# A change to a kernel

A Trainium2 kernel in raw Bass. Each change is traced through the code before it is run; then its result is given, and at the end why.

## The inputs

From the reference program:

~~~python
kernel_name = 'mk_cond_resid_d4_seqx_r4_1e3813'
~~~

The reference program's inputs, by name, type and shape:

~~~text
x: float32 [16, 256, 256]
cond_1024: float32 [16, 256]
L0_cond_Wx: float32 [256, 256]
L0_cond_Wh: float32 [256, 256]
L0_cond_b: float32 [256]
L1_cond_Wx: float32 [256, 1024]
L1_cond_Wh: float32 [256, 1024]
L1_cond_b: float32 [1024]
L2_cond_gate_w: float32 [768, 4]
L2_cond_gate_b: float32 [4]
L2_cond_time_w: float32 [256, 8]
L2_cond_time_b: float32 [8]
L2_cond_ew1: float32 [4, 256, 1024]
L2_cond_eb1: float32 [4, 1024]
L2_cond_ew2: float32 [4, 1024, 256]
L2_cond_eb2: float32 [4, 256]
L2_cond_sw1: float32 [256, 1024]
L2_cond_sb1: float32 [1024]
L2_cond_sw2: float32 [1024, 256]
L2_cond_sb2: float32 [256]
L3_cond_base_up: float32 [256, 256]
L3_cond_base_down: float32 [256, 256]
L3_cond_ln_gamma: float32 [256]
L3_cond_ln_beta: float32 [256]
L3_cond_W1: float32 [256, 256]
L3_cond_bias1: float32 [256]
L3_cond_W2: float32 [256, 8192]
L3_cond_bias2: float32 [8192]
~~~

## The kernel

This version passes the check below. Parts that the changes do not touch are left out, as marked.

~~~python
from contextlib import ExitStack
import concourse.bass as bass
import numpy as np
from concourse import mybir
F32 = mybir.dt.float32
F16 = mybir.dt.float16
I32 = mybir.dt.int32
ALU = mybir.AluOpType
ACT = mybir.ActivationFunctionType
AX_X = mybir.AxisListType.X
P = 128
B, T, D = 16, 256, 256
C = D // P
U = 16
# ... lines 15 to 24 left out
HI, LO = 0, 1
# ... lines 26 to 35 left out
def build_program(nc, a, out, scratch):
    ctx = ExitStack()
    with ctx:
        def sb(name, shape, dt):
            return ctx.enter_context(nc.sbuf_tensor(name, shape, dt))
        def sem(name):
            return ctx.enter_context(nc.semaphore(name))
# ... lines 43 to 47 left out
        seq = sb("seq", [P, 12288], F16)
        LW = seq[:, 0:8192].rearrange("p (h w c n) -> p h w c n", h=2, w=2, c=C)
        RW = seq[:, 8192:10240].rearrange("p (h w c n) -> p h w c n", h=2, w=2, c=C)
        stage = [sb(f"stage{i}", [P, 2048], F32) for i in range(2)]
        brow = WE[0:64, 2 * SHARED].rearrange("p h n -> p (h n)")
        bias_rows = brow[:, 0:2 * 5 * D].bitcast(F32)
        bias_hi = brow[:, 10 * D:15 * D]
        before_sw2 = WE[:, 2 * SHARED + 1].rearrange("p h n -> p (h n)").bitcast(F32)
        rnn_raw = before_sw2[:, 0:2 * C * D].rearrange("p (w c n) -> p w c n", w=2, c=C)
        AW1 = before_sw2[:, 2 * C * D:3 * C * D].rearrange("p (c n) -> p c n", c=C)
        bias_pad = sb("bias_pad", [P, 5 * D], F16)
# ... lines 59 to 62 left out
        XR = seq[:, 10240:11264].rearrange("p (h c t b) -> p h c t b", h=2, c=C, t=U)
        XS = seq[:, 11264:12288].rearrange("p (g h c t b) -> p g h c t b", g=2, h=2, c=C, t=G)
# ... lines 65 to 99 left out
        cond = sb("cond", [B, D], F32)
# ... lines 101 to 103 left out
        gamma, beta = lnwb[:, 0:D], lnwb[:, D:2 * D]
# ... lines 105 to 109 left out
        rows = sb("rows", [P, 2, Q * C, R, LOW_D], F16)
        bank = [ctx.enter_context(nc.psum_tensor(f"bank{i}", [P, 512], F32)) for i in range(8)]
        FIG, OB = bank[0:2], bank[2:4]
        RB, HB, YB = bank[4], bank[5:7], bank[7]
        low_bank = HB[0][:, 256:256 + LOW_N]
        x_bank = [bank[0:4], [*bank[5:8], bank[1]]]
        mid_bank = [bank[0:2], bank[6:8]]
        place = [0]
        def late(*shape):
            n = int(np.prod(shape))
            place[0] += n
            flat = seq[:, 2 * (place[0] - n):2 * place[0]].bitcast(F32)
            names = ["i", "j", "k", "l"][:len(shape)]
            return flat.rearrange(f"p ({' '.join(names)}) -> p {' '.join(names)}", **dict(zip(names, shape)))
        lg, pr, rank, w_be = [late(E, B) for _ in range(4)]
        g1, g2 = late(B), late(B)
        before = late(E, E, B)
        oh, oh_s = late(2, E, B), late(2, E, B)
        wmask = late(E, 3, B)
        wprod = late(2, E, 3, B)
        wslot = late(2, 3, B)
        tmp_bm, b1sel = late(2, B, M), late(2, B, M)
        tmp_y = late(C, 3 * B)
        ybias = late(C, 3, B)
        idx_f = late(2, B)
        xhl_flat = XHL[:].rearrange("p h c b t -> p (h c b t)")
        xin = xhl_flat.bitcast(F32).rearrange("p (s b d) -> p s b d", s=2, b=B)
        w2_in = stage[1].rearrange("p (c n) -> p c n", c=C)
        dead = stage[0]
# ... lines 139 to 149 stand in the diff
            ld_x0 ld_x1 ld_x2 ld_x3 ld_x4 ld_x5 ld_x6 ld_x7
            ld_updown ld_low0 ld_low1 ld_low2 ld_low3 st_scratch st_out0 st_out1
            a_whi v_wlo g_const v_const pe_x a_x v_x
            pe_cond v_cond a_cond v_gate pe_gate a_gate v_xr v_x2p v_sum
            a_xr p_xr pe_rx pe_r a_rh  p_rlo p_x1 p_x1h p_x1l
            ld_gate_bias p_gate_bias a_fig_seed a_o_seed pe_fig pe_o a_fig v_ig v_c2 a_tc v_hh v_h2 v_hl v_x2
            pe_h a_g v_gh v_gl pe_d v_y
            pe_mod v_seg v_oh v_wm v_idx v_ln a_ln v_own p_b1 p_bias pe_w2 v_low a_low v_lowlo ld_bias2
            pe_ad v_ad v_x3 pe_e0 pe_e1 v_e0 v_e1 a_e0 a_e1 v_w0 v_w1 a_x3 p_x3
            pe_id pe_mid a_mid v_mid pe_out a_out""".split()
        s = {n: sem(n) for n in names}
        block = ctx.enter_context(nc.Block())
        PIECE = 256
        N_RNN, N_LSTM, N_MATRIX = 1, 16, 8
        LSTM_SPLIT = N_RNN + N_LSTM
        SHARED_SPLIT = LSTM_SPLIT + 2 * N_MATRIX
        ALL_SPLIT = SHARED_SPLIT + 2 * E * N_MATRIX
        def rnn_piece():
            flat = lambda t: t.rearrange("p w c n -> p (w c n)")
            return flat(rnn_raw), S_RNN, flat(RW[:, HI]), flat(RW[:, LO])
        def lstm_piece(i):
            w, c, gate = i // 8, i // 4 % 2, i % 4
            scale = (S_LSTM, S_LSTM / 2)[w] * (2 if gate == 3 else 1)
            at = slice(gate * D, (gate + 1) * D)
            return (stage[w][:, (i % 8) * PIECE:(i % 8 + 1) * PIECE], scale, LW[:, HI, w, c, at], LW[:, LO, w, c, at])
        def shared_piece(i):
            w, at = i // N_MATRIX, slice(i % N_MATRIX * PIECE, (i % N_MATRIX + 1) * PIECE)
            j = 2 * SHARED + w
            return stage[w][:, at], (S_W1, S_W2)[w], WE[:, j, HI, at], WE[:, j, LO, at]
        def expert_piece(j, i):
            at = slice(i * PIECE, (i + 1) * PIECE)
            part_ = lambda h: WE[:, bass.ds(j, 1), h, at].rearrange("p o n -> p (o n)")
            return stage[0][:, at], S_W1, part_(HI), part_(LO)
# ... lines 183 to 190 left out
        def small_tables(engine):
# ... lines 192 to 199 left out
            assert len(small) == N_SMALL
            for dst, src in small:
                engine.dma_start(dst, src).then_inc(s["ld_small"], 16)
        def adapter_steps(engine, step):
            first, turns = 3, 2
            for b in range(first):
                step(b, b, b > 0, True, True, True)
            for i in range(turns):
                for k in range(4):
                    step(i * 4 + (first + k), (first + k) % 4, True, True, True, True)
            for b in range(first + 4 * turns, B + 1):
                step(b, b % 4, True, b < B, b + 1 < B, b + 2 < B)
        @block.sync
        def _(sp):
            with nc.allow_non_contiguous_dma(reason="small tables, once"):
# ... lines 215 to 225 left out
                for row in (0, 32):
                    sp.dma_start(bias_rows[row:row + 1, 0:4 * D],
                                 a["L1_cond_b"].rearrange("(a n) -> a n", a=1)).then_inc(s["ld_bias"], 16)
                    sp.dma_start(bias_rows[row:row + 1, 4 * D:5 * D],
# ... lines 230 to 245 left out
                for j in range(2 * E):
                    def load_expert():
                        sp.wait_ge(s["v_wlo"], SHARED_SPLIT + j * N_MATRIX if j else LSTM_SPLIT + N_MATRIX)
                        src = a[("L2_cond_ew1", "L2_cond_ew2")[j % 2]][j // 2]
                        sp.dma_start(stage[0][:, :].rearrange("p (c n) -> p c n", c=(C, M)[j % 2]), wide(src)
# ... lines 251 to 257 left out
                    for t in range(4):
                        at = j * 1024 + t * LOW_N
                        sp.dma_start(low_bias[32 * t:32 * t + 32, :],
                                     a["L3_cond_bias2"][at:at + LOW_N].partition_broadcast(2 * B)
# ... lines 262 to 267 left out
                for dst, name in ((down, "L3_cond_base_down"), (up, "L3_cond_base_up")):
# ... lines 269 to 271 left out
                for g in range(Q * C):
                    for place, h in enumerate((HI, LO, HI) if g // C in LEFT else (HI, HI, LO)):
                        for t in range(4):
                            at = g % C * P + t * LOW_D
                            dst = scratch[place, :, g // C, at:at + LOW_D].rearrange("(b r) d -> b r d", r=R)
# ... lines 277 to 285 left out
            def step(b, r, prev, this, next1, next2):
                if not isinstance(b, int) or b + 4 < B:
# ... lines 288 to 297 left out
        def _(pool):
# ... lines 299 to 306 left out
            def rnn_step(blk, r):
# ... lines 308 to 313 left out
                nc.gpsimd.tensor_tensor(RH[:, slot, LO], rf[:, slot], RH[:, slot, HI], ALU.subtract
                                        ).then_inc(s["p_rlo"], 1)
                nc.gpsimd.tensor_tensor(x1, x, h, ALU.add).then_inc(s["p_x1"], 1)
                xs = XS[:, (r // G) % 2]
                nc.gpsimd.tensor_tensor(xs[:, HI, :, r % G, :],
                                        X[:, :, :, bass.ds(blk * U + r, 1)].rearrange("p c b o -> p c (b o)"),
                                        rf[:, slot], ALU.add).then_inc(s["p_x1h"], 1)
                pool.wait_ge(s["p_x1"], 2 * n + 1)
                pool.wait_ge(s["p_x1h"], n + 1)
                nc.gpsimd.tensor_tensor(xs[:, LO, :, r % G, :], x1s[:, slot], xs[:, HI, :, r % G, :],
                                        ALU.subtract).then_inc(s["p_x1l"], 1)
                nc.gpsimd.tensor_copy(x, x1).then_inc(s["p_x1"], 1)
            pool.wait_ge(s["a_xr"], 1)
            nc.gpsimd.tensor_tensor(XR[:, LO, 0], X[:, 0, :, 0:U].rearrange("p b t -> p t b"),
                                    XR[:, HI, 0], ALU.subtract).then_inc(s["p_xr"], 1)
# ... lines 329 to 342 left out
            for e in range(E):
# ... lines 344 to 348 left out
                if e:
                    TT(b1sel, b1sel, tmp_bm, ALU.add).then_inc(s["p_b1"], 1)
# ... lines 351 to 355 left out
            for e in range(E):
# ... lines 357 to 362 left out
                TT(flat, flat, more, ALU.add).then_inc(s["p_bias"], 1)
# ... lines 364 to 366 left out
            for b in range(B):
                for seg, (lo, hi_) in enumerate(SEGMENTS):
                    x = X[:, :, bass.ds(b, 1), lo:hi_].rearrange("p c o t -> p c (o t)")
                    y = ybias[:, :, seg, bass.ds(b, 1)].to_broadcast([P, C, hi_ - lo])
                    TT(x, x, y, ALU.add).then_inc(s["p_bias"], 1)
# ... lines 372 to 374 left out
            def x3_lo(b, slot):
                pool.wait_ge(s["a_x3"], b + 1)
                x = X[:, :, bass.ds(b, 1), :].rearrange("p c o t -> p c (o t)")
                TT(X3[:, slot, LO], x, X3[:, slot, HI], ALU.subtract).then_inc(s["p_x3"], 1)
# ... lines 379 to 382 left out
        def _(act):
            act.sem_inc(s["a_g"], M)
            with nc.allow_non_contiguous_dma(reason="small tables, once"):
                for dst, src in ((gamma[:, :], a["L3_cond_ln_gamma"].partition_broadcast(B)),
# ... lines 387 to 389 left out
                    act.dma_start(dst, src).then_inc(s["ld_first"], 16)
            act.wait_ge(s["v_ln"], 1)
            nc.scalar.activation(st[:, 1:2], st[:, 3:4], ACT.Sqrt).then_inc(s["a_ln"], 1)
            def weight_hi(piece):
                view, scale, hi, _lo = piece
                nc.scalar.activation(hi, view, ACT.Copy, scale=scale).then_inc(s["a_whi"], 1)
            def x_first_half(i):
                act.wait_ge(s["pe_x"], i + 1)
                nc.scalar.activation(x_tiles(0, i), bank[i % 4][:, :].rearrange("p (b t) -> p b t", b=4), ACT.Copy
# ... lines 399 to 402 left out
            nc.scalar.activation(XR[:, HI, 0], X[:, 0, :, 0:U].rearrange("p b t -> p t b"), ACT.Copy
# ... lines 404 to 406 left out
            for m in range(C):
# ... lines 408 to 410 left out
                hid = bank[4][:, 64 + m * B:64 + (m + 1) * B].rearrange("p (o b) -> p o b", o=1).to_broadcast([P, 2, B])
# ... lines 412 to 417 left out
            def rnn_step(blk, r):
# ... lines 419 to 421 left out
                if not isinstance(n, int) or n >= 2:
# ... lines 423 to 439 left out
            def seed(n_read, bank_, tiles, steps, done):
# ... lines 441 to 443 left out
                nc.scalar.activation(bank_[:, 0:n].rearrange("p (m t) -> p m t", t=steps * B),
                                     gate_bias[:, tiles].rearrange("p (m o) -> p m o", o=1).to_broadcast(
                                         [P, tiles.stop - tiles.start, steps * B]), ACT.Copy).then_inc(s[done], 1)
# ... lines 447 to 451 left out
            def x_hi(blk, c):
                act.wait_ge(s["pe_rx"], blk)
                nc.scalar.activation(XR[:, HI, c], X[:, c, :, blk * U:(blk + 1) * U].rearrange("p b t -> p t b"),
                                     ACT.Copy).then_inc(s["a_xr"], 1)
# ... lines 456 to 478 left out
            def block_steps(it, first, last, matrix=False):
                for u in range(U):
# ... lines 481 to 485 left out
                    if not first:
# ... lines 487 to 491 left out
                    for i in SHARED_PIECES[u] if first else ():
# ... lines 493 to 495 left out
                            act.wait_ge(s["v_const"], 6)
                        weight_hi(shared_piece(i))
                    if matrix and u == HI_WINDOW:
                        low_hi(it - 1)
                    if matrix and u in EXPERT_WINDOWS:
                        i = EXPERT_WINDOWS.index(u)
                        if i == 0:
                            act.wait_ge(s["ld_stage0"], it * 16 + 32)
                        weight_hi(expert_piece(it - 1, i))
            def low_hi(g):
                act.wait_ge(s["v_low"], g + 1)
                nc.scalar.activation(rows[:, HI, bass.ds(g, 1)].rearrange("p o r d -> p d (o r)"),
                                     low_f[:].rearrange("p (d r) -> p d r", r=R), ACT.Copy, scale=S_LOW
                                     ).then_inc(s["a_low"], 1)
            block_steps(0, True, False)
            for it in range(1, 2 * E + 1):
                block_steps(it, False, False, matrix=True)
            for it in range(2 * E + 1, NB - 1):
                block_steps(it, False, False)
            block_steps(NB - 1, False, True)
            for m in range(M):
                shared_gelu(NB * M + m, m)
                if m == 1:
                    act.wait_ge(s["v_gate"], 3)
                    nc.scalar.activation(pr, lg, ACT.Exp).then_inc(s["a_gate"], 1)
                    nc.scalar.preload_act_table_set(GELU_TANH_SET)
            act.wait_ge(s["p_b1"], 2 * E - 1)
            def x3_hi(b, slot):
                if not isinstance(b, int) or b >= 4:
# ... lines 525 to 530 stand in the diff
                    slot, m = j // M, j % M
# ... lines 532 to 537 stand in the diff
            for b in range(2):
# ... lines 539 to 549 stand in the diff
                    x3_hi(b + 2, (r + 2) % 4)
                if this:
                    for m in range(C):
                        act.wait_ge(s["pe_mid"], b * 2 + m + 1)
                        if m == 0 and (not isinstance(b, int) or b >= 2):
                            act.wait_ge(s["v_mid"], b * 2 - 2)
                        nc.scalar.activation(mid[:, slot, m, :], mid_bank[slot][m][:, 0:256], ACT.Gelu,
                                             scale=1 / S_AD).then_inc(s["a_mid"], 1)
                if next2:
                    weff_hi(0, b + 2, slot, False)
                if prev:
                    for tt in range(2):
                        act.wait_ge(s["pe_out"], b * 2 + (tt - 1))
                        if tt == 0 and (not isinstance(b, int) or b >= 3):
                            act.wait_ge(s[f"st_out{1 - slot}"], in_slot(b - 3, 1 - slot))
                        nc.scalar.activation(y4[:, 1 - slot, tt, :], bank[2 + tt][:, 0:256], ACT.Copy, scale=1 / S_AD
# ... lines 566 to 573 stand in the diff
            dve.sem_inc(s["v_gl"], M)
            dve.sem_inc(s["v_y"], 1)
            dve.sem_inc(s["v_x3"], 6)
            own = [0]
            def free(ins):
                own[0] += 1
                ins.then_inc(s["v_own"], 1)
            def link(ins):
                free(ins)
                dve.wait_ge(s["v_own"], own[0])
            V = nc.vector
            def weight_lo(n, piece):
                view, scale, hi, lo = piece
                dve.wait_ge(s["a_whi"], n + 1)
                V.scalar_tensor_tensor(lo, view, scale, hi, ALU.mult, ALU.subtract).then_inc(s["v_wlo"], 1)
            def x_out(half, i):
                dve.wait_ge(s["pe_x"], half * 8 + i + 1)
                V.tensor_copy(x_tiles(half, i), x_bank[half][i % 4][:, :].rearrange("p (b t) -> p b t", b=4)
                              ).then_inc(s["v_x"], 1)
            V.memset(bias_pad[:], 0.0).then_inc(s["v_const"], 1)
            V.memset(ones_pad[:], 1.0).then_inc(s["v_const"], 1)
            V.memset(ones_e[:, :], 1.0).then_inc(s["v_const"], 1)
            V.memset(c2[:], 0.0).then_inc(s["v_const"], 1)
            dve.wait_ge(s["ld_cond"], 16)
            link(V.reduce_sum(st[:, 0:1], cond[:, :], AX_X))
            link(V.tensor_scalar(st[:, 1:2], st[:, 0:1], 1.0 / D, None, ALU.mult))
            link(V.tensor_scalar(ln[:, :], cond[:, :], st[:, 1:2], None, ALU.subtract))
            link(V.tensor_tensor(sq[:, :], ln[:, :], ln[:, :], ALU.mult))
            link(V.reduce_sum(st[:, 2:3], sq[:, :], AX_X))
            V.tensor_scalar(st[:, 3:4], st[:, 2:3], 1.0 / D, 1e-5, ALU.mult, ALU.add).then_inc(s["v_ln"], 1)
# ... lines 604 to 606 left out
            V.tensor_copy(condT[:].rearrange("p c b -> p (c b)"), bank[4][:, 0:C * B]).then_inc(s["v_cond"], 1)
# ... lines 608 to 612 left out
            link(V.tensor_tensor(lasth(RH, LO), flat, lasth(RH, HI), ALU.subtract))
            link(V.tensor_copy(lasth(LH, HI), cond2[:]))
            V.tensor_tensor(lasth(LH, LO), cond2[:], lasth(LH, HI), ALU.subtract).then_inc(s["v_cond"], 1)
# ... lines 616 to 619 left out
            V.tensor_tensor(ln[:, :], ln[:, :], beta[:, :], ALU.add).then_inc(s["v_ln"], 1)
# ... lines 621 to 623 left out
            V.tensor_copy(lnT[:].rearrange("p c b -> p (c b)"), bank[4][:, C * B:2 * C * B]).then_inc(s["v_cond"], 1)
            dve.wait_ge(s["ld_bias"], 64)
            dve.wait_ge(s["v_const"], 4)
            def bias_parts(lo, hi_, scale):
                link(V.tensor_scalar(bias_hi[:, lo:hi_], bias_rows[:, lo:hi_], scale, None, ALU.mult))
                link(V.tensor_copy(bias_pad[0:1, lo:hi_], bias_hi[0:1, lo:hi_]))
                link(V.scalar_tensor_tensor(bias_pad[32:33, lo:hi_], bias_rows[32:33, lo:hi_], scale,
                                            bias_hi[32:33, lo:hi_], ALU.mult, ALU.subtract))
            xcb = X[:].rearrange("p c b t -> p (c b) t")
            xhl = XHL[:].rearrange("p h c b t -> p h (c b) t")
            def x_lo(blk, c):
                dve.wait_ge(s["a_xr"], 2 * blk + c)
                V.tensor_tensor(XR[:, LO, c], X[:, c, :, blk * U:(blk + 1) * U].rearrange("p b t -> p t b"),
                                XR[:, HI, c], ALU.subtract).then_inc(s["v_xr"], 1)
            def split_x2(blk, piece):
                at = bass.ds(blk * U, U)
                if piece == 0:
                    dve.wait_ge(s["v_x2"], blk * U + U)
                    V.tensor_copy(xhl[:, HI, :, at], xcb[:, :, at]).then_inc(s["v_x2p"], 1)
                elif piece == 1:
                    dve.wait_ge(s["v_x2p"], blk * 2 + 1)
                    V.tensor_tensor(xhl[:, LO, :, at], xcb[:, :, at], xhl[:, HI, :, at], ALU.subtract
                                    ).then_inc(s["v_x2p"], 1)
                else:
                    half = slice((piece - 2) * B, (piece - 1) * B)
                    V.reduce_sum(blocksum[:, half, bass.ds(blk, 1)], xcb[:, half, at], AX_X).then_inc(s["v_sum"], 1)
            def split_last(part_):
                lo, hi_, at = ((0, 12, 0), (12, U, 2))[part_]
# ... lines 652 to 654 left out
                dve.wait_ge(s["v_x2p"], (NB - 1) * 2 + at + 1)
                V.tensor_tensor(xhl[:, LO, :, t], xcb[:, :, t], xhl[:, HI, :, t], ALU.subtract
                                ).then_inc(s["v_x2p"], 1)
            def add_y(blk):
                dve.wait_ge(s["pe_d"], blk * M + 2 * M)
                at = bass.ds(blk * U, U)
                V.scalar_tensor_tensor(xcb[:, :, at], YB[:, :].rearrange("p (a t) -> p a t", t=U), 1 / S_W2,
                                       xcb[:, :, at], ALU.mult, ALU.add).then_inc(s["v_y"], 1)
            def shared_lo(tile, m):
                dve.wait_ge(s["a_g"], tile + 1)
                V.tensor_tensor(GH[:, m % 4, LO], gel[:, m % 2], GH[:, m % 4, HI], ALU.subtract
                                ).then_inc(s["v_gl"], 1)
            def split_g(tile, m):
# ... lines 668 to 671 left out
                V.tensor_tensor(GH[:, m % 4, LO], gel[:, m % 2], GH[:, m % 4, HI], ALU.subtract
                                ).then_inc(s["v_gl"], 1)
            def lstm_step(blk, u):
# ... lines 675 to 677 left out
                hl = LH[:, slot, LO].rearrange("p c b -> p (c b)")
# ... lines 679 to 683 left out
                V.scalar_tensor_tensor(fc[:], tf, 1.0, c2[:], ALU.add, ALU.mult)
                V.scalar_tensor_tensor(ig[:], ti, 1.0, tg, ALU.add, ALU.mult).then_inc(s["v_ig"], 1)
                dve.wait_ge(s["v_ig"], n + 1)
                V.scalar_tensor_tensor(c2[:], fc[:], 0.5, ig[:], ALU.mult, ALU.add).then_inc(s["v_c2"], 1)
                dve.wait_ge(s["a_tc"], n + 1)
                V.scalar_tensor_tensor(hh, to[:], 1.0, tc[:], ALU.add, ALU.mult).then_inc(s["v_hh"], 1)
                if not isinstance(n, int) or n > 0:
                    dve.wait_ge(s["v_x2"], n)
                V.scalar_tensor_tensor(h2[:], to[:], 1.0, tc[:], ALU.add, ALU.mult).then_inc(s["v_h2"], 1)
                dve.wait_ge(s["v_h2"], n + 1)
                V.tensor_tensor(hl, h2[:], hh, ALU.subtract).then_inc(s["v_hl"], 1)
                dve.wait_ge(s["p_x1"], n * 2 + 2)
                V.scalar_tensor_tensor(x, h2[:], 0.5, x, ALU.mult, ALU.add).then_inc(s["v_x2"], 1)
            dve.wait_ge(s["v_x"], 4)
            V.tensor_copy(XR[:, HI, 1], X[:, 1, :, 0:U].rearrange("p b t -> p t b")).then_inc(s["v_xr"], 1)
            bias_parts(4 * D, 5 * D, S_RNN)
            dve.sem_inc(s["v_const"], 1)
            dve.wait_ge(s["v_xr"], 1)
            V.tensor_tensor(XR[:, LO, 1], X[:, 1, :, 0:U].rearrange("p b t -> p t b"),
                            XR[:, HI, 1], ALU.subtract).then_inc(s["v_xr"], 1)
            weight_lo(0, rnn_piece())
            bias_parts(0, 3 * D, S_LSTM)
            bias_parts(3 * D, 4 * D, 2 * S_LSTM)
# ... lines 707 to 728 left out
            def seg_sums2():
                dve.wait_ge(s["v_own"], own[0])
                link(V.tensor_tensor(part[:, 0], part[:, 0], part[:, 1], ALU.add))
                link(V.tensor_tensor(segsum[:, 0:2], segsum[:, 0:2], part[:, 0, 0:2], ALU.add))
                link(V.tensor_tensor(segsum[:, 1:3], segsum[:, 1:3], part[:, 0, 2:4], ALU.add))
            def means():
                tail = segsum[:, 2:3, :].to_broadcast([P, 2, C * B])
                link(V.tensor_tensor(gate_in[:, 1:3], segsum[:, 0:2], tail, ALU.add))
                link(V.tensor_tensor(gate_in[:, 0], gate_in[:, 1], segsum[:, 1], ALU.add))
# ... lines 738 to 742 left out
            def silu_cond():
                dve.wait_ge(s["a_cond"], 3)
                link(V.scalar_tensor_tensor(silu[:], tcond[:], 1.0, cond2[:], ALU.add, ALU.mult))
                V.tensor_scalar(silu[:], silu[:], 0.25, None, ALU.mult).then_inc(s["v_seg"], 1)
            def last_weights():
                link(V.tensor_scalar(gate_last[:], gate_w[:, 0:C], 1.0 / counts[0], None, ALU.mult))
                for k in (1, 2):
                    link(V.scalar_tensor_tensor(gate_last[:], gate_w[:, C * k:C * k + C], 1.0 / counts[k], gate_last[:],
                                                ALU.mult, ALU.add))
            def modulation():
                dve.wait_ge(s["pe_mod"], 1)
                free(V.tensor_scalar(scale_e[:, :], z_e[:, B:2 * B], time_b[:, 0:1], 1.0, ALU.add, ALU.add))
                free(V.tensor_scalar(shift_e[:, :], z_e[:, 2 * B:3 * B], time_b[:, 1:2], None, ALU.add))
# ... lines 756 to 759 left out
            extras = {2: seg_sums, 3: lambda: cut_sums(HI), 4: lambda: cut_sums(LO), 5: seg_sums2, 7: means,
                      8: means2, 9: modulation, 10: last_weights, 1: silu_cond}
            def add_bias(g):
                dve.wait_ge(s["pe_w2"], g + 1)
                dve.wait_ge(s["ld_bias2"], g * 64 + 64)
                V.tensor_tensor(low_f[:], low_bank, low_bias[:], ALU.add).then_inc(s["v_low"], 1)
            def low_lo(g):
                dve.wait_ge(s["a_low"], g + 1)
                part_ = lambda h: rows[:, h, bass.ds(g, 1)].rearrange("p o r d -> p d (o r)")
                V.scalar_tensor_tensor(part_(LO), low_f[:].rearrange("p (d r) -> p d r", r=R), S_LOW, part_(HI),
                                       ALU.mult, ALU.subtract).then_inc(s["v_lowlo"], 1)
            def block_steps(it, first, last, xr, matrix=False):
                for u in range(U):
# ... lines 773 to 775 left out
                    if not first:
# ... lines 777 to 782 left out
                    for i in SHARED_PIECES[u] if first else ():
                        weight_lo(LSTM_SPLIT + i, shared_piece(i))
                    if matrix and u == ADD_WINDOW:
                        add_bias(it - 1)
                    if matrix and u == LO_WINDOW:
                        low_lo(it - 1)
                    if matrix and u in EXPERT_WINDOWS:
# ... lines 790 to 795 left out
                    if not first and u == (U - 2 if last else U - 1):
# ... lines 797 to 799 left out
            for it in range(1, 2 * E + 1):
                block_steps(it, False, False, True, matrix=True)
# ... lines 802 to 811 left out
            link(V.scalar_tensor_tensor(lg_e[:, :], z_e[:, 0:B], gate_b[:, 0:1], scale_e[:, :], ALU.add, ALU.mult))
            link(V.tensor_tensor(lg_e[:, :], lg_e[:, :], shift_e[:, :], ALU.add))
# ... lines 814 to 818 left out
            V.tensor_tensor(lg, lg_all, every(g1), ALU.subtract).then_inc(s["v_gate"], 1)
# ... lines 820 to 843 left out
            link(V.scalar_tensor_tensor(idx_f, oh[:, :, 2], 2.0, oh[:, :, 1], ALU.mult, ALU.add))
            link(V.scalar_tensor_tensor(idx_f, oh[:, :, 3], 3.0, idx_f, ALU.mult, ALU.add))
# ... lines 846 to 852 left out
            def chosen():
                link(V.tensor_tensor(w_be, oh[:, 0], oh[:, 1], ALU.add))
                link(V.tensor_tensor(w_be, w_be, pr, ALU.mult))
            def weight_sums():
                link(V.reduce_sum(g1, last_e(w_be), AX_X))
                link(V.tensor_scalar(g1, g1, 1e-8, None, ALU.add))
# ... lines 859 to 863 left out
                for e, seg in ((1, 1), (2, 0)):
                    free(V.memset(wmask[:, e, seg], 0.0))
                dve.wait_ge(s["v_own"], own[0])
                dve.sem_inc(s["v_wm"], 1)
            def slot_products():
                for k in range(2):
                    free(V.tensor_tensor(wprod[:, k], by_seg(oh_s[:, k]), wmask, ALU.mult))
                dve.wait_ge(s["v_own"], own[0])
            def slot_weights():
                for k in range(2):
                    free(V.reduce_sum(wslot[:, k], wprod[:, k].rearrange("p e s b -> p s b e"), AX_X))
                dve.wait_ge(s["v_own"], own[0])
            def up_scaled():
                dve.wait_ge(s["pe_ad"], 1)
                V.tensor_scalar(upT[:].rearrange("p c n -> p (c n)"), bank[5][:, :], S_AD, None, ALU.mult
                                ).then_inc(s["v_ad"], 1)
            def down_scaled():
                V.tensor_scalar(down, down, S_AD, None, ALU.mult).then_inc(s["v_ad"], 1)
            def routed_split(i, n):
                split_g((NB + 1) * M + i * (4 * M) + n, n)
            def routed_out(b, k, seg):
                lo, hi_ = SEGMENTS[seg]
                if seg == 0:
                    dve.wait_ge(s["pe_d"], (NB + 1) * M + b * (2 * M) + (k + 1) * M)
                    if k == 0:
                        dve.wait_ge(s["p_bias"], 2 * E + b * 3 + 3)
                    else:
                        dve.wait_ge(s["v_x3"], 6 + b * 6 + 3)
                x = X[:, :, bass.ds(b, 1), lo:hi_].rearrange("p c o t -> p (c o) t")
# ... lines 893 to 901 stand in the diff
                        up_scaled()
                    if i == 1 and n == 7:
                        down_scaled()
                    if n % M in (2, 3, 4):
                        slot = n // M - 1
                        routed_out(i * 2 + slot // 2, slot % 2, n % M - 2)
            routed_split(0, 0)
            chosen()
            routed_split(0, 1)
            weight_sums()
            routed_split(0, 2)
            weights()
            routed_split(0, 3)
            masks()
            routed_split(0, 4)
            slot_products()
            for i in range(B // 2 - 1):
                routed_pair(i, False)
# ... lines 920 to 936 stand in the diff
                    add_eff(0, b + 2, slot, False)
                if next1:
                    add_eff(1, b + 1, 1 - slot, isinstance(b, int) and b < 1)
                if this:
                    dve.wait_ge(s["a_mid"], b * 2 + 2)
                    if not isinstance(b, int) or b >= 2:
                        dve.wait_ge(s["pe_out"], b * 2 - 2)
                    V.tensor_copy(MH[:, slot, HI], mid[:, slot]).then_inc(s["v_mid"], 1)
                    dve.wait_ge(s["v_mid"], b * 2 + 1)
                    V.tensor_tensor(MH[:, slot, LO], mid[:, slot], MH[:, slot, HI], ALU.subtract
                                    ).then_inc(s["v_mid"], 1)
                if next2:
# ... lines 949 to 958 stand in the diff
            MM = nc.tensor.matmul
            def three(out_, w, x, start, stop=False):
                MM(out_, w(HI), x(HI), start=start, stop=False, skip_group_check=True)
                MM(out_, w(LO), x(HI), start=False, stop=False, skip_group_check=True)
                return MM(out_, w(HI), x(LO), start=False, stop=stop, skip_group_check=True)
            pe.sem_inc(s["pe_h"], M)
            pe.sem_inc(s["pe_d"], M)
            pe.wait_ge(s["g_const"], 5)
            pe.wait_ge(s["ld_cond"], 16)
            for c in range(C):
                last = nc.tensor.transpose(bank[4][:, c * B:(c + 1) * B], cond[:, c * P:(c + 1) * P], idf[0:B, 0:B])
            last.then_inc(s["pe_cond"], 1)
            def transpose_x(half, i):
                if i % C == 0:
                    pe.wait_ge(s[f"ld_x{half * 4 + i // C}"], 16)
                if half == 0 and i >= 4:
                    pe.wait_ge(s["v_x" if i % 2 else "a_x"], (i - 4) // 2 + 1)
                elif half == 1 and i < 4:
                    pe.wait_ge(s["v_x"], 4)
                    pe.wait_ge(s["a_x"], 4)
                elif half == 1:
                    pe.wait_ge(s["v_x"], 4 + i - 3)
                for k in range(4):
                    last = nc.tensor.transpose(x_bank[half][i % 4][:, k * P:(k + 1) * P],
                                               xin[:, half, 4 * (i // C) + k, (i % C) * P:(i % C + 1) * P], idf[:])
                last.then_inc(s["pe_x"], 1)
            for i in range(8):
                transpose_x(0, i)
            pe.wait_ge(s["v_ln"], 2)
            pe.wait_ge(s["v_cond"], 1)
            for c in range(C):
                last = nc.tensor.transpose(bank[4][:, (C + c) * B:(C + c + 1) * B], ln[:, c * P:(c + 1) * P],
# ... lines 991 to 994 left out
            for m in range(C):
                for c in range(C):
                    last = MM(bank[4][:, 64 + m * B:64 + (m + 1) * B], AW1[:, c, m * P:(m + 1) * P], lnT[:, c, :],
                              start=(m == 0 and c == 0), stop=(c == C - 1), skip_group_check=True)
            last.then_inc(s["pe_cond"], 1)
            def rnn_x(blk):
# ... lines 1001 to 1005 left out
                for m in range(C):
                    z = RB[:, m * 256:(m + 1) * 256]
                    MM(z, bias_pad[:, 4 * D + m * P:4 * D + (m + 1) * P], ones_pad[:, 0:256],
# ... lines 1009 to 1013 left out
            def rnn_step(blk, r):
# ... lines 1015 to 1017 left out
                if not isinstance(n, int) or n > 0:
                    pe.wait_ge(s["a_rh"], n)
                for m in range(C):
                    for c in range(C):
                        for h in (HI, LO):
                            MM(z[:, m, r], RW[:, h, 1, c, m * P:(m + 1) * P], RH[:, old, HI, c],
                               start=False, stop=False, skip_group_check=True)
                if not isinstance(n, int) or n > 0:
                    pe.wait_ge(s["p_rlo"], n)
                for m in range(C):
                    for c in range(C):
                        last = MM(z[:, m, r], RW[:, HI, 1, c, m * P:(m + 1) * P], RH[:, old, LO, c],
                                  start=False, stop=(c == C - 1), skip_group_check=True)
                last.then_inc(s["pe_r"], 1)
            def lstm_step(blk, u):
                n = blk * U + u
                old = (u + 1) % 2
                def tile_at(bank_, steps, i, tile):
                    at = i * steps * B + u % steps * B
                    return bank_[:, at:at + B], tile
                fig = [tile_at(FIG[u // H % 2], H, i, tile) for i, tile in enumerate(FIG_TILES)]
                o = [tile_at(OB[u // G], G, i, tile) for i, tile in enumerate(O_TILES)]
                if not isinstance(n, int) or n > 0:
                    pe.wait_ge(s["v_hh"], n)
                for gates, done in ((fig, "pe_fig"), (o, "pe_o")):
                    for z, tile in gates:
                        for c in range(C):
                            for h in (HI, LO):
                                MM(z, LW[:, h, 1, c, tile * P:(tile + 1) * P], LH[:, old, HI, c],
                                   start=False, stop=False, skip_group_check=True)
                    if gates is fig and (not isinstance(n, int) or n > 0):
                        pe.wait_ge(s["v_hl"], n)
                    for z, tile in gates:
                        for c in range(C):
                            last = MM(z, LW[:, HI, 1, c, tile * P:(tile + 1) * P], LH[:, old, LO, c],
# ... lines 1053 to 1059 left out
            def down_(tile, j, w, first, last_, ybank):
                pe.wait_ge(s["v_gl"], tile + 1)
                for c in range(C):
                    last = three(ybank[:, c * 256:(c + 1) * 256], lambda h: w(h, c),
                                 lambda h: GH[:, j % 4, h], first and c == 0, last_)
# ... lines 1065 to 1154 left out
            def block_steps(it, first, last, rx, matrix=False):
                for u in range(U):
# ... lines 1157 to 1159 left out
                    elif u == 7:
                        modulation()
                    elif u == 11:
# ... lines 1163 to 1177 left out
                    if not first:
# ... lines 1179 to 1183 left out
                    if matrix:
# ... lines 1185 to 1192 left out
            for it in range(1, 2 * E + 1):
                block_steps(it, False, False, True, matrix=True)
# ... lines 1195 to 1207 left out
            pe.wait_ge(s["ld_updown"], 32)
            pe.wait_ge(s["a_g"], (NB + 1) * M)
            for l in range(C):
                for kk in range(C):
                    last = nc.tensor.transpose(bank[5][:, l * 256 + kk * P:l * 256 + (kk + 1) * P],
                                               up[:, kk, l * P:(l + 1) * P], idf[:])
            last.then_inc(s["pe_ad"], 1)
            pe.wait_ge(s["v_idx"], 1)
            pe.wait_ge(s["v_wlo"], ALL_SPLIT)
            we = WE[:].rearrange("p j h n -> p (j h n)")
            def expert_of(b, k):
                return pe.value_load(idx[0:1, k, bass.ds(b, 1)], min_val=0, max_val=E - 1)
            def routed_hidden(b, j, expert):
                m = j % M
                tile = (NB + 1) * M + b * (2 * M) + j
                hidden(tile, lambda h, c: we[:, bass.ds(expert * (4 * C * F) + ((h * C + c) * F + m * P), P)],
                       lambda h, c: XHL[:, h, c, bass.ds(b, 1), :].rearrange("p o t -> p (o t)"),
                       bank[j % 4], lambda: pe.wait_ge(s["a_g"], tile - 3))
            def routed_down(b, j, expert):
                k, m = j // M, j % M
                if m == 0:
                    pe.wait_ge(s["v_x3"], b * 6 + 3 + 3 * k)
                down_((NB + 1) * M + b * (2 * M) + j, j,
                      lambda h, c: we[:, bass.ds(expert * (4 * M * D) + (((2 + h) * M + m) * D + c * P), P)],
                      m == 0, m == M - 1, [YB, bank[6]][k])
            def routed_pair(i, last):
                batches = [i * 2, i * 2 + 1]
                experts = {0: expert_of(i * 2, 0)}
# ... lines 1236 to 1253 stand in the diff
                    pe.wait_ge(s[f"ld_low{slot}"], in_quarter(b, slot))
                if not first:
                    pe.wait_ge(s[f"v_e{n}"], b)
                for c in range(C):
# ... lines 1258 to 1263 stand in the diff
                    pe.wait_ge(s["p_x3"], b + 1)
                    pe.wait_ge(s["v_w0"], b + 1)
                    if not isinstance(b, int) or b >= 2:
                        pe.wait_ge(s["a_mid"], b * 2 - 2)
# ... lines 1268 to 1274 stand in the diff
                    matrix(0, b + 2, (r + 2) % 4, False)
                if next1:
                    matrix(1, b + 1, (r + 1) % 4, False)
                if prev:
                    if not isinstance(b, int) or b >= 2:
                        pe.wait_ge(s["a_out"], b * 2 - 2)
                    for tt in range(2):
                        for c in range(C):
                            for h in (HI, LO):
                                last = MM(bank[2 + tt][:, c * P:(c + 1) * P], X3[:, (r + 3) % 4, h, c, tt * P:(tt + 1) * P],
                                          id64[:], start=(c == h == 0), stop=False, skip_group_check=True)
                    last.then_inc(s["pe_id"], 1)
                    pe.wait_ge(s["v_mid"], b * 2)
                    pe.wait_ge(s["v_w1"], b)
# ... lines 1289 to 1299 stand in the diff
    FILL[max(2 * _m - 1, 1)].append(("h", _m))
    FILL[min(2 * _m + 2, 14)].append(("d", _m))
N_SCRATCH = 16 * Q * C * 3 * 4
N_FIRST, N_SMALL = 4, 14
LSTM_PIECES = [0, 0, 2, 2] + [1] * 12
X_STEPS = list(range(4, 12))
X_HI_FIRST, X_LO_FIRST = (11, 12), (13, 14)
X_HI, X_LO = (4, 6), (8, 10)
FIG_STEP = 10
SPLIT_WINDOWS = (0, 0, 3, 13)
SHARED_PIECES = [(u,) for u in range(U - 2)] + [(U - 2, U - 1), ()]
LOW_N = 256
LOW_D = LOW_N // R
LOW_WINDOWS = (12, 13)
ADD_WINDOW, HI_WINDOW, LO_WINDOW = 14, 14, 15
LEFT = (1, 2)
GELU_TANH_SET = "gelu_apprx_tanh_and_others"
GELU_SET = "gelu_and_others"
def kernel(**inputs):
    import numpy as _np
    import concourse.bacc as _bacc
    from concourse.bass_utils import run_bass_kernel_spmd as _run
    nc = _bacc.Bacc("TRN2", target_bir_lowering=False, num_devices=1, dynamic_dma_scratch_size=4096)
    arrays, aps = {}, {}
    for name, value in inputs.items():
        v = _np.ascontiguousarray(value)
        arrays[f"in_{name}"] = v
        aps[name] = nc.dram_tensor(f"in_{name}", v.shape, mybir.dt.from_np(v.dtype), kind="ExternalInput").ap()
    out = nc.dram_tensor("out", (B, T, D), F32, kind="ExternalOutput").ap()
    scratch = nc.dram_tensor("scratch", (3, B * R, Q, D), F16, kind="Internal").ap()
# ... lines 1330 to 1332 left out
~~~

## The check

Each version is built for the chip and then run in the instruction-level simulator with its race detector on. The run must end, and the outputs must be finite and agree with the reference within bounds. A version can fail by a data race, a semaphore race, a deadlock, NaN or inf, wrong values, a read of memory that it has not written, or a refusal by the build. The simulator fills memory that was never written with NaN and refuses most reads of bytes that still belong to an earlier tile.

## Change 1, to the kernel above

~~~diff
--- before.py
+++ after.py
@@ -139,11 +139,18 @@
         down, up, upT = [dead[:, i * C * D:(i + 1) * C * D].rearrange("p (c n) -> p c n", c=C) for i in range(3)]
         low = [stage[1][0:K3, 512 * i:512 * (i + 1)].bitcast(F16) for i in range(4)]
         adead = WE[:].rearrange("p j h n -> p (j h n)")
-        weff = adead[:, 0:4096].rearrange("p (s q h c n) -> p s q h c n", s=2, q=2, h=2, c=C)
         X3 = seq[:, 2 * place[0]:2 * place[0] + 4096].rearrange("p (s h c t) -> p s h c t", s=4, h=2, c=C)
         MH = adead[:, 6144:8192].rearrange("p (s h c t) -> p s h c t", s=2, h=2, c=C)
         fdead = adead[:, 8192:16384].bitcast(F32)
         weff_f = fdead[:, 0:2048].rearrange("p (s q c n) -> p s q c n", s=2, q=2, c=C)
+        beside = 2 * place[0] + 4096
+        assert beside + 3072 <= 12288
+        weff_home = {(0, 0): seq[:, beside:beside + 1024], (1, 0): seq[:, beside + 1024:beside + 2048],
+                     (0, 1): seq[:, beside + 2048:beside + 3072], (1, 1): adead[:, 0:1024]}
+        weff = {at: home.rearrange("p (h c n) -> p h c n", h=2, c=C) for at, home in weff_home.items()}
+        early_f = dead[:, 3 * C * D:4 * C * D].rearrange("p (c n) -> p c n", c=C)
+        EARLY = ((0, 0), (0, 1), (1, 0))
+        EARLY_PAIR = B // 2 - 2
         mid = fdead[:, 2048:3072].rearrange("p (s c t) -> p s c t", s=2, c=C)
         y4 = fdead[:, 3072:4096].rearrange("p (s k d) -> p s k d", s=2, k=2)
         names = """ld_stage0 ld_stage1 ld_small ld_first ld_cond ld_bias ld_rnn
@@ -525,6 +532,12 @@
                     act.wait_ge(s["pe_id"], b - 3)
                 nc.scalar.activation(X3[:, slot, HI], X[:, :, bass.ds(b, 1), :].rearrange("p c o t -> p c (o t)"),
                                      ACT.Copy).then_inc(s["a_x3"], 1)
+            def weff_hi(n, b, slot, first):
+                act.wait_ge(s[f"v_e{n}"], b + 1)
+                if not first:
+                    act.wait_ge(s[("pe_mid", "pe_out")[n]], b * 2 - 2)
+                src = early_f if (n, b) in EARLY else weff_f[:, slot, n]
+                nc.scalar.activation(weff[slot, n][:, HI], src, ACT.Copy).then_inc(s[f"a_e{n}"], 1)
             def routed_pair(i):
                 for n in range(4 * M):
                     j = n % (2 * M)
@@ -532,6 +545,9 @@
                     gelu((NB + 1) * M + i * (4 * M) + n, j, 1 / S_W1,
                          b1sel[:, slot, bass.ds(i * 2 + n // (2 * M), 1), m:m + 1].rearrange("p a b -> p (a b)"),
                          bank[0:4])
+                    if i == EARLY_PAIR and n in (12, 20, 28):
+                        e = EARLY[n // 8 - 1]
+                        weff_hi(*e, e[1], True)
             for i in range(B // 2 - 1):
                 routed_pair(i)
             act.wait_ge(s["v_x3"], 6 + 6 * 2)
@@ -539,11 +555,6 @@
                 x3_hi(b, b)
             routed_pair(B // 2 - 1)
             nc.scalar.preload_act_table_set(GELU_SET)
-            def weff_hi(n, b, slot, first):
-                act.wait_ge(s[f"v_e{n}"], b + 1)
-                if not first:
-                    act.wait_ge(s[("pe_mid", "pe_out")[n]], b * 2 - 2)
-                nc.scalar.activation(weff[:, slot, n, HI], weff_f[:, slot, n], ACT.Copy).then_inc(s[f"a_e{n}"], 1)
             def step(b, r, prev, this, next1, next2):
                 slot = r % 2
                 if next2:
@@ -566,8 +577,6 @@
                                              ).then_inc(s["a_out"], 1)
                 if next1:
                     weff_hi(1, b + 1, 1 - slot, isinstance(b, int) and b < 1)
-            for n, b in ((0, 0), (0, 1), (1, 0)):
-                weff_hi(n, b, b, True)
             adapter_steps(act, step)
         @block.vector
         def _(dve):
@@ -893,9 +902,32 @@
                 V.scalar_tensor_tensor(
                     x, [YB, bank[6]][k][:, :].rearrange("p (c t) -> p c t", c=C)[:, :, lo:hi_],
                     wslot[:, k, seg, bass.ds(b, 1)], x, ALU.mult, ALU.add).then_inc(s["v_x3"], 1)
+            def add_eff(n, b, slot, first):
+                dve.wait_ge(s[f"pe_e{n}"], b + 1)
+                if not first:
+                    dve.wait_ge(s[f"v_w{n}"], b - 1)
+                V.tensor_tensor(early_f if (n, b) in EARLY else weff_f[:, slot, n],
+                                bank[4 + n][:, :].rearrange("p (c n) -> p c n", c=C),
+                                (down, upT)[n], ALU.add).then_inc(s[f"v_e{n}"], 1)
+            def weff_lo(n, b, slot):
+                dve.wait_ge(s[f"a_e{n}"], b + 1)
+                src = early_f if (n, b) in EARLY else weff_f[:, slot, n]
+                V.tensor_tensor(weff[slot, n][:, LO], src, weff[slot, n][:, HI], ALU.subtract
+                                ).then_inc(s[f"v_w{n}"], 1)
+            def early_matrix(n):
+                k, stage_ = divmod(n - 8, 8)
+                if stage_ == 0:
+                    dve.wait_ge(s["v_ad"], 2)
+                    if k:
+                        dve.wait_ge(s["v_w0"], k)
+                    add_eff(*EARLY[k], EARLY[k][1], True)
+                elif stage_ == 6:
+                    weff_lo(*EARLY[k], EARLY[k][1])
             def routed_pair(i, last):
                 for n in range(5, 4 * M + (0 if last else 5)):
                     routed_split(i, n)
+                    if i == EARLY_PAIR and 8 <= n < 32:
+                        early_matrix(n)
                     if i == 0 and n == 6:
                         slot_weights()
                     if i == 1 and n == 6:
@@ -920,17 +952,6 @@
             routed_pair(B // 2 - 1, True)
             for seg in range(3):
                 routed_out(B - 1, 1, seg)
-            dve.wait_ge(s["v_ad"], 2)
-            def add_eff(n, b, slot, first):
-                dve.wait_ge(s[f"pe_e{n}"], b + 1)
-                if not first:
-                    dve.wait_ge(s[f"v_w{n}"], b - 1)
-                V.tensor_tensor(weff_f[:, slot, n], bank[4 + n][:, :].rearrange("p (c n) -> p c n", c=C),
-                                (down, upT)[n], ALU.add).then_inc(s[f"v_e{n}"], 1)
-            def weff_lo(n, b, slot):
-                dve.wait_ge(s[f"a_e{n}"], b + 1)
-                V.tensor_tensor(weff[:, slot, n, LO], weff_f[:, slot, n], weff[:, slot, n, HI], ALU.subtract
-                                ).then_inc(s[f"v_w{n}"], 1)
             def step(b, r, prev, this, next1, next2):
                 slot = r % 2
                 if next2:
@@ -949,10 +970,6 @@
                     weff_lo(0, b + 2, slot)
                 if next1:
                     weff_lo(1, b + 1, 1 - slot)
-            for n, b in ((0, 0), (0, 1), (1, 0)):
-                add_eff(n, b, b, True)
-            for n, b in ((0, 0), (0, 1), (1, 0)):
-                weff_lo(n, b, b)
             adapter_steps(dve, step)
         @block.tensor
         def _(pe):
@@ -1236,18 +1253,16 @@
                 if not last:
                     batches.append(i * 2 + 2)
                 for n in range(4 * M):
+                    if i == EARLY_PAIR and n % 8 == 4 and n < 24:
+                        if n == 20:
+                            pe.wait_ge(s["v_ad"], 1)
+                        matrix(*EARLY[n // 8], EARLY[n // 8][1], n != 12)
                     for t, job in ((n + 2, routed_hidden), (n, routed_down)):
                         p_, j = t // (2 * M), t % (2 * M)
                         if p_ < len(batches):
                             if t // M not in experts:
                                 experts[t // M] = expert_of(batches[p_], j // M)
                             job(batches[p_], j, experts[t // M])
-            first = expert_of(0, 0)
-            for j in range(2):
-                routed_hidden(0, j, first)
-            for i in range(B // 2 - 1):
-                routed_pair(i, False)
-            routed_pair(B // 2 - 1, True)
             def matrix(n, b, slot, first):
                 lq, rq = ((2, 3), (1, 0))[n]
                 if n == 0:
@@ -1258,6 +1273,12 @@
                     last = MM(bank[4 + n][:, c * 256:(c + 1) * 256], low[slot][:, lq * D + c * P:lq * D + (c + 1) * P],
                               low[slot][:, rq * D:(rq + 1) * D], start=(c == 0), stop=True, skip_group_check=True)
                 last.then_inc(s[f"pe_e{n}"], 1)
+            first = expert_of(0, 0)
+            for j in range(2):
+                routed_hidden(0, j, first)
+            for i in range(B // 2 - 1):
+                routed_pair(i, False)
+            routed_pair(B // 2 - 1, True)
             def step(b, r, prev, this, next1, next2):
                 slot = r % 2
                 if this:
@@ -1268,7 +1289,7 @@
                     for m in range(C):
                         for c in range(C):
                             last = three(mid_bank[slot][m][:, 0:256],
-                                         lambda h: weff[:, slot, 0, h, c, m * P:(m + 1) * P],
+                                         lambda h: weff[slot, 0][:, h, c, m * P:(m + 1) * P],
                                          lambda h: X3[:, r, h, c, :], c == 0, c == C - 1)
                         last.then_inc(s["pe_mid"], 1)
                 if next2:
@@ -1289,11 +1310,8 @@
                     for tt in range(2):
                         for l in range(C):
                             last = three(bank[2 + tt][:, 0:256], lambda h: MH[:, 1 - slot, h, l, tt * P:(tt + 1) * P],
-                                         lambda h: weff[:, 1 - slot, 1, h, l, :], False, l == C - 1)
+                                         lambda h: weff[1 - slot, 1][:, h, l, :], False, l == C - 1)
                         last.then_inc(s["pe_out"], 1)
-            matrix(0, 0, 0, True)
-            matrix(0, 1, 1, False)
-            matrix(1, 0, 0, True)
             adapter_steps(pe, step)
 FILL = [[] for _ in range(U)]
 for _m in range(M):
~~~

### Trace

1. The hunks, in order.
- Layout: `weff` becomes a dict of four F16 homes, three in `seq` from `beside` and one at `adead[:, 0:1024]`. `early_f` is the last quarter of `stage[0]`. `EARLY` and `EARLY_PAIR` are new.
- ACT: `weff_hi` moves above `routed_pair` and is called at n = 12, 20, 28 of the early pair. The trailing loop of three is removed.
- DVE: `add_eff` and `weff_lo` move up. `early_matrix` is called at 8 <= n < 32. The `v_ad` wait and the two trailing loops are removed.
- PE: `matrix` is called at n = 4, 12, 20 of the early pair. Its def is placed before the calls, and the three trailing calls are removed. The step reads use the new indexing.

2. Sizes. C = 2. `stage[0]` is 2048 wide and is viewed as (M, 256), so M = 8; `oh[:, :, 3]` is the last expert row used, so E = 4. The `late` sums in F32 elements are 256 (four of 64), 32, 256, 256, 192, 384, 96, 512, 96, 96 and 32, which total 2208. X3 then lies at 4416 to 8512, and `beside` = 8512. The assertion is 11584 <= 12288, so it holds. The homes are [0,0] at 8512–9536, [1,0] at 9536–10560 and [0,1] at 10560–11584. They do not overlap each other, X3 or the late tables.

3. Key order: do the dict keys agree with the uses? The keys are (slot, n), while EARLY holds (n, b). EARLY gives (0,0), (0,1), (1,0) with slot = b, that is weff[0,0], weff[1,0] and weff[0,1], exactly the three homes in `seq`. PE reads `weff[slot, 0]` and `weff[1 - slot, 1]`, the same convention. Each home is "p (h c n)" with n = 256, so `[:, HI]` is [P, 2, 256], which matches `early_f` and `weff_f[:, slot, n]`. The keys stay Python ints because `adapter_steps` uses range.

4. Are the new bytes in `seq` dead at pair 6? 8512–11584 covers parts of RW, XR and XS, which the recurrences read. PE reads them in blocks that precede the routed part, and the Trainium skill's TensorE page says that matmuls start and complete in program order. The first ACT write follows a gelu of pair 6, which needs a PE hidden product issued after all those reads. Pool's XS writes were consumed by those matmuls. DVE's LO write follows a_e. No printed line uses this range later.

5. Is `early_f` free? `dead` columns 1536–2048 lie beyond `down`, `up` and `upT` (0–1536). The last expert pieces were read by ACT and DVE, and `weight_lo` waits `a_whi` on the same DVE queue that later writes `early_f`. PE also waits `v_wlo` at ALL_SPLIT before the routed part. The buffer aliases among the omitted early lines cannot be seen, but none printed touches this quarter.

6. Why not `weff_f` early? It sits in `adead[:, 8192:16384]`, live expert weights in pairs 6 and 7. All three early uses have (n, b) in EARLY, so they choose `early_f`. The step uses (0, b+2) and (1, b+1), never in EARLY, and select `weff_f`. The [1,1] home, in expert 0's bytes, is first written in step 0 after `v_e1` >= 2. That follows `pe_e1` >= 2 from `matrix(1, 1)`, issued after the last routed matmul.

7. Rotation of the single `early_f` buffer.
- n = 8, k = 0: waits `v_ad` 2 and `pe_e0` >= 1, writes, `v_e0` = 1. ACT at 12 waits `v_e0` >= 1 and reads; `a_e0` = 1. n = 14: `weff_lo` waits `a_e0` >= 1; `v_w0` = 1.
- n = 16, k = 1: waits `v_w0` >= 1 and `pe_e0` >= 2, writes, `v_e0` = 2. ACT at 20 gives `a_e0` = 2; n = 22 gives `v_w0` = 2.
- n = 24, k = 2: waits `v_w0` >= 2 and `pe_e1` >= 1, writes. ACT at 28 gives `a_e1` = 1; n = 30 gives `v_w1` = 1.
Each overwrite waits for DVE's read, and that read waited for ACT's. The same-engine read after write is also ordered, through v_e to a_e.

8. PSUM. Bank 4 takes `matrix(0,0)` at PE n = 4, then `matrix(0,1)` at n = 12. The flag `n != 12` is False there, so `v_e0` >= 1 is awaited and DVE has finished reading bank 4. Bank 5 takes `matrix(1,0)` at n = 20, after `v_ad` >= 1. The `up_scaled` read of bank 5 raises the first `v_ad`, since it is called before `down_scaled`, in pair 1. Routed work uses banks 0–3, YB = bank 7 and bank 6, so no open accumulation group shares banks 4 or 5. `start=(c == 0)` clears the bank's bits, and the c = 1 half overwrites onto clear bits, which is the PSUM page's disjoint-column idiom. The older users of bank 4 (recurrence and gating) precede many PE waits on ACT and DVE.

9. Deadlock, followed by hand in pair 6. PE issues hidden n+2 and down n.
- Before n = 12, PE has issued hidden up to 13 and down up to 11. `matrix(0,1)` needs DVE to pass n = 8, which needs gelu 8 and `pe_e0` = 1 from n = 4. Both exist.
- ACT at 12 waits on DVE's n = 8, and DVE there needs gelu only up to 8. DVE n = 9 to 13 needs gelu 9 to 13; ACT does 12 before its wait and 13 after it, and the wait depends on n = 8 only.
- DVE n = 14 needs ACT's 12. DVE n = 16 needs PE's n = 12 and gelu 16, whose hidden is issued at PE n = 14. PE n = 14 needs `v_gl` for tile 14, which DVE's split produces before `early_matrix(14)`.
- PE n = 16 needs `v_x3` for (12, 0), done by DVE at n = 10 to 12.
- DVE 24 needs PE 20, whose `v_ad` wait was met in pair 1. ACT 20 and 28 need DVE 16 and 24. DVE 30 needs ACT 28. Every dependence points backwards.
The inner waits of `gelu` and `split_g` are partly omitted; the indices leave them the distances they had.

10. Low tables. `matrix(0,0)` waits `ld_low0` and `matrix(0,1)` waits `ld_low1`. `matrix(1,0)` reuses slot 0, already awaited. The lines that issue the first loads are left out. Their source, the scratch rows, is filled once the matrix blocks have made `rows`, long before pair 6. A wait in them on the end of the routed part would hang, but nothing printed shows one.

11. Handover to the steps. Step 0 waits `v_w0` >= 1, and the `v_w1` waits still count from the same values. `matrix(0, 2)` waits `v_e0` >= 2. `weff_hi(0, 2, 0, False)` waits `pe_mid` >= 2, which is step 0's last read of weff[0,0]. `weff_hi(1, 2)` waits `pe_out` >= 2, after the read of weff[0,1] for b = 0. The removed `v_ad` wait is repeated in `early_matrix`.

12. Operands and tables. `add_eff` has one PSUM and one SBUF input. `weff_lo` has two SBUF inputs, both starting at partition 0, so the quadrant hang does not arise. The early ACT Copy runs under the tanh-gelu set. The Trainium skill's ScalarE page calls copy filler present in every set, so no wrong table is read. Every moved function is defined before its first call, and EARLY_PAIR = 6 falls inside the first loop on all three engines.

13. Weighing: no fault was met. The riskiest new access is the reuse of the one `early_f`, closed by `dve.wait_ge(s["v_w0"], k)`. The next is bank 5, closed by `pe.wait_ge(s["v_ad"], 1)`. What remains open is the omitted low-table loads and possible hidden aliases. The forecast is a pass.

Verdict before the run: it passes the check (chance of passing: 88 in 100).

### Result

The version failed with a data race.

~~~text
PsumBankConflict: PSUM bank conflict (core 0): DVE READ(bank6) and the earlier PE WRITE(bank6) both use PSUM bank 6, partitions 0-31, and nothing orders them: the earlier instruction is PE instruction #23076 and engine DVE is only synchronized with PE instructions through #23055.
Prior Instruction I-51222 :  PE Matmult out=[dt.float32@bank6_set:[[512, 128], [1, 256]]] in=[dt.float16@seq_set+5696:[[12288, 128], [1, 256]], dt.float16@seq_set+10304:[[12288, 128], [1, 128]]] start_tensor_calc=False stop_tensor_calc=False tile_size=(128, 128) tile_position=(0, 0) 
Current Instruction I-13169 : DVE TensorScalarPtr wait:S[v_x3]>=99 out=[dt.float32@X_set+3840:[[8192, 128], [4096, 2], [1, 85]]] in=[dt.float32@bank6_set:[[512, 128], [256, 2], [1, 85]], dt.float32@seq_set+1439:[[6144, 128], [1, 1]], dt.float32@X_set+3840:[[8192, 128], [4096, 2], [1, 85]]] op0=AluOpType.mult reverse0=False op1=AluOpType.add reverse1=False apply_transpose=False is_tensor_scalar_addr=False is_scalar_tensor_tensor=True is_tensor_tensor_scan=False negate_second_output=False  update:S[v_x3]++1
~~~

## Trying a fix

The reader waits for `v_x3` at 99 = 6 + 15*6 + 3, so it is `routed_out(15, 1, 0)`. The PE write takes X3 at 5696 (slot 1, HI, c = 1) and weights at 10304 = 9536 + 768 (`weff[1, 0]`, LO, c = 1). It is step 1's product into `mid_bank[1][0]`, bank 6.

Formerly step 0's `v_w0` wait followed DVE's trailing `weff_lo`, hence every `routed_out`. Moving those calls into pair 6 lets `v_w0` reach 2 early. PE's last `v_x3` wait, in `routed_down`, asks only 96.

PE must see all 6 + 6 * 16 = 102 before step 1's mid products. That also covers bank 7, `mid_bank[1][1]`, read by `routed_out(15, 0)`. Waiting there leaves step 0 untouched; its banks 0 and 1 are covered through `v_gl`.

~~~diff
--- before.py
+++ after.py
@@ -1285,4 +1285,6 @@
                     pe.wait_ge(s["p_x3"], b + 1)
                     pe.wait_ge(s["v_w0"], b + 1)
+                    if b == 1:
+                        pe.wait_ge(s["v_x3"], 6 + 6 * B)
                     if not isinstance(b, int) or b >= 2:
                         pe.wait_ge(s["a_mid"], b * 2 - 2)
~~~

At 102 DVE has finished every read of banks 6 and 7, so step 1 may overwrite both. DVE's last `routed_out` calls need only `pe_d` from PE products issued before step 0, so the wait cannot close a cycle. Batch 1 is a plain int in the first three steps. What remains is another order that the removed trailing loops supplied; ACT's reads of X and the writes into `adead` appear ordered through PE, though some lines are left out. Chance of passing: 86 in 100.

The patched version passed the check.

The run confirms that the wait for 102 orders every `routed_out` before step 1's mid products; the patched version was not run on a chip. It cures the fault and gives up only the overlap of those products with the last bank 6 reads. Bank 7 did not need it: `routed_out(15, 0)` precedes the n = 31 split, whose `v_gl` the last down product awaits. The wait could also stand after the last `routed_pair`, holding step 0 too.

## Why change 1 failed

A semaphore wait orders only what its counted increment follows. Before the change, `pe.wait_ge(s["v_w0"], b + 1)` protected bank 6 because `weff_lo` stood behind every `routed_out` on the DVE queue. The trailing `matrix(0, 1, 1, False)` ordered it too, by its wait on `v_e0`, whose increments moved forward as well. By the Trainium skill's PSUM page, an overlap on one bank and quadrant raises `PSUM_COLLISION` and spoils reads. The matmul could also overwrite sums not yet read, so a chip's result can be wrong (not run).

The trace in hindsight. Step 11 stopped too soon, at a sentence that is true of the counts: "Step 0 waits `v_w0` >= 1, and the `v_w1` waits still count from the same values." The counts are unchanged, but the increments moved ahead of the last DVE reads, and what they implied was not re-derived. Step 8 checked banks 4 and 5 only. It named bank 6 as routed work and never set it beside `mid_bank = [bank[0:2], bank[6:8]]`.

The other waits of step 1 could not help. It skips the `a_mid` wait, since b >= 2 is false. `p_x3` needs little: `x3_hi` for the first batches starts after `act.wait_ge(s["v_x3"], 6 + 6 * 2)`. Step 13 was wrong in its list of what remained open, which leaves out bank 6, and in its forecast of a pass. Steps 2, 3 and 7 hold on recount.

To carry over. When a producer is moved earlier on its queue, list every later wait on its semaphore and every access that used to precede the increment there, and check that each buffer or PSUM bank guarded only through that order is still ordered.
